# A change to a kernel

A Trainium2 kernel in Tile for eight cores. Each change is traced through the code before it is run; then its result is given, and at the end why.

## The inputs

From the reference program:

~~~python
kernel_name = 'mk_vit_tower_cls_d1_tok_img1024_r4_96278c'
~~~

The reference program's inputs, by name, type and shape, before any split over the cores:

~~~text
x: bfloat16 [64, 3, 96, 96]
cls_tok: bfloat16 [1, 1, 256]
L0_tok_W_lin: bfloat16 [256, 768]
L0_tok_b_lin: bfloat16 [256]
L0_tok_class_token: bfloat16 [1, 1, 256]
L0_tok_position_embeddings: bfloat16 [1, 37, 256]
L0_attn_w_qkv: bfloat16 [768, 256]
L0_attn_w_proj: bfloat16 [256, 256]
L0_attn_b_proj: bfloat16 [256]
L0_attn_w_dwc: bfloat16 [256, 3]
L0_attn_b_dwc: bfloat16 [256]
L0_ffn_gate_w: bfloat16 [8, 256]
L0_ffn_gate_b: bfloat16 [8]
L0_ffn_rms_w: bfloat16 [8]
L0_ffn_w1: bfloat16 [8, 256, 512]
L0_ffn_b1: bfloat16 [8, 512]
L0_ffn_w2: bfloat16 [8, 512, 256]
L0_ffn_b2: bfloat16 [8, 256]
~~~

## The kernel

This version passes the check below.

~~~python
import numpy as np
import ml_dtypes
from contextlib import ExitStack
from concourse import mybir
BF = mybir.dt.bfloat16
F32 = mybir.dt.float32
ALU = mybir.AluOpType
ACTF = mybir.ActivationFunctionType
AX = mybir.AxisListType
NG = 2
GI = 4
NT = 38
GT = GI * NT
TT = 76
D = 256
E = 8
H = 512
def input_shard_spec():
    return {"x": (("core_a", "core_b", "hbm"), None, None, None)}
def const_table():
    t = np.zeros((128, 344), np.float32)
    t[:, 0:128] = np.eye(128)
    t[:, 128:136] = np.kron(np.eye(8), np.ones((16, 1)))
    t[:, 136:264] = np.kron(np.eye(8), np.ones((16, 16)))
    t[0:NT, 264] = 1
    t[64:64 + NT, 265] = 1
    sel = np.zeros((40, 2, NT), np.float32)
    sel[0, :, 0] = 1
    sel[1, :, 1] = 1
    for j in range(1, NT):
        sel[j + 1, :, j] = 1
    sel[39, :, 2:] = 1
    t[0:40, 266:342] = sel.reshape(40, TT)
    return t.astype(ml_dtypes.bfloat16)
def kernel(tc, ins, outs):
    nc = tc.nc
    out = outs[0]
    with ExitStack() as ctx:
        cst = ctx.enter_context(tc.sbuf_pool(name="cst", bufs=1))
        gp = ctx.enter_context(tc.sbuf_pool(name="gp", bufs=2))
        wk = ctx.enter_context(tc.sbuf_pool(name="wk", bufs=4))
        php = ctx.enter_context(tc.psum_pool(name="php", bufs=2))
        pf = ctx.enter_context(tc.psum_pool(name="pf", bufs=3))
        pe = ctx.enter_context(tc.psum_pool(name="pe", bufs=2))
        py = ctx.enter_context(tc.psum_pool(name="py", bufs=1))
        x_rows = ins["x"].rearrange("i c (h p) w -> (i c h) (p w)", p=16)
        xs = [cst.tile([72, 1536], BF, name=f"xs{g}") for g in range(NG)]
        ct = cst.tile([128, 344], BF, name="ct")
        wlin = cst.tile([128, 2, 768], BF, name="wlin")
        wqkv = cst.tile([128, 6, D], BF, name="wqkv")
        wproj = cst.tile([128, 2, D], BF, name="wproj")
        crow = cst.tile([40, D], BF, name="crow")
        ctd = nc.inline_tensor(const_table(), name="const_table")
        nc.sync.dma_start(out=xs[0][:], in_=x_rows[0:72, :])
        nc.scalar.dma_start(out=ct[:], in_=ctd[:, :])
        nc.scalar.dma_start(out=wlin[:], in_=ins["L0_tok_W_lin"].rearrange("(a p) f -> p a f", p=128))
        nc.sync.dma_start(out=crow[0:1, :], in_=ins["cls_tok"].rearrange("a b d -> (a b) d"))
        nc.sync.dma_start(out=crow[1:2, :], in_=ins["L0_tok_class_token"].rearrange("a b d -> (a b) d"))
        nc.gpsimd.dma_start(out=crow[2:39, :], in_=ins["L0_tok_position_embeddings"].rearrange("a b d -> (a b) d"))
        nc.gpsimd.dma_start(out=crow[39:40, :], in_=ins["L0_tok_b_lin"].rearrange("(a d) -> a d", a=1))
        nc.sync.dma_start(out=wqkv[:], in_=ins["L0_attn_w_qkv"].rearrange("(a p) f -> p a f", p=128))
        nc.sync.dma_start(out=xs[1][:], in_=x_rows[72:144, :])
        nc.sync.dma_start(out=wproj[:], in_=ins["L0_attn_w_proj"].rearrange("(a p) f -> p a f", p=128))
        ident, hb8, bm, par, sel = ct[:, 0:128], ct[:, 128:136], ct[:, 136:264], ct[:, 264:266], ct[0:40, 266:342]
        nc.scalar.preload_act_table(ACTF.Gelu)
        mhalf = cst.tile([128, 2], F32, name="mhalf")
        ebase = cst.tile([128, 2, 8], F32, name="ebase")
        ones = cst.tile([128, 128], BF, name="ones")
        zero = cst.tile([128, 128], BF, name="zero")
        nc.vector.memset(zero[:], 0.0)
        nc.vector.memset(ones[:], 1.0)
        nc.vector.memset(mhalf[:], -0.5)
        eps6 = cst.tile([128, 1], F32, name="eps6")
        nc.vector.memset(eps6[:], 1e-6)
        nc.vector.memset(ebase[:], float(np.e))
        warm = cst.tile([128, 2], F32, name="warm")
        nc.gpsimd.tensor_tensor(warm[:], ebase[:, 0, 0:2], mhalf[:], ALU.pow)
        wdwc = cst.tile([128, 2, 3], BF, name="wdwc")
        bdwc = cst.tile([128, 2], BF, name="bdwc")
        bproj = cst.tile([1, D], BF, name="bproj")
        gatew = cst.tile([8, D], BF, name="gatew")
        gateb = cst.tile([1, 8], BF, name="gateb")
        rmsw = cst.tile([1, 8], BF, name="rmsw")
        b1r = cst.tile([8, H], BF, name="b1r")
        b2r = cst.tile([8, D], BF, name="b2r")
        with nc.allow_non_contiguous_dma("small parameter columns"):
            nc.gpsimd.dma_start(out=wdwc[:], in_=ins["L0_attn_w_dwc"].rearrange("(a p) t -> p a t", p=128))
            nc.gpsimd.dma_start(out=bdwc[:], in_=ins["L0_attn_b_dwc"].rearrange("(a p) -> p a", p=128))
        nc.gpsimd.dma_start(out=bproj[:], in_=ins["L0_attn_b_proj"].rearrange("(a d) -> a d", a=1))
        nc.gpsimd.dma_start(out=b1r[:], in_=ins["L0_ffn_b1"][:, :])
        nc.gpsimd.dma_start(out=b2r[:], in_=ins["L0_ffn_b2"][:, :])
        nc.gpsimd.dma_start(out=gatew[:], in_=ins["L0_ffn_gate_w"][:, :])
        nc.gpsimd.dma_start(out=gateb[:], in_=ins["L0_ffn_gate_b"].rearrange("(a d) -> a d", a=1))
        nc.gpsimd.dma_start(out=rmsw[:], in_=ins["L0_ffn_rms_w"].rearrange("(a d) -> a d", a=1))
        w1 = [cst.tile([128, 2, H], BF, name=f"w1_{e}") for e in range(E)]
        w2 = [cst.tile([128, 4, D], BF, name=f"w2_{e}") for e in range(E)]
        for e in range(E):
            nc.sync.dma_start(out=w1[e][:], in_=ins["L0_ffn_w1"][e].rearrange("(p a) h -> p a h", a=2))
            nc.sync.dma_start(out=w2[e][:], in_=ins["L0_ffn_w2"][e].rearrange("(p a) d -> p a d", a=4))
        xT = [cst.tile([128, 6, GI, NT], BF, name=f"xT{g}") for g in range(NG)]
        xhT = [cst.tile([128, 2, GI, 64], BF, name=f"xhT{g}") for g in range(NG)]
        k3 = [cst.tile([128, 2, GI, 64], BF, name=f"k3{g}") for g in range(NG)]
        aL = [cst.tile([128, 2, GI, NT], BF, name=f"aL{g}") for g in range(NG)]
        aR = [cst.tile([128, 2, GI, NT], BF, name=f"aR{g}") for g in range(NG)]
        for g in range(NG):
            nc.vector.memset(xT[g][:, :, :, 0:2], 0.0)
        for g in range(NG):
            nc.gpsimd.memset(xhT[g][:, :, :, NT:64], 0.0)
            nc.gpsimd.memset(k3[g][:, :, :, NT:64], 1.0)
            nc.gpsimd.memset(aL[g][:], 0.0)
            nc.gpsimd.memset(aR[g][:], 0.0)
        wlT = cst.tile([128, 6, D], BF, name="wlT")
        wqT = cst.tile([128, 2, 768], BF, name="wqT")
        wpT = cst.tile([128, 2, D], BF, name="wpT")
        wpj = cst.tile([128, 3, 2, D], BF, name="wpj")
        taps = cst.tile([128, 2, 3], F32, name="taps")
        pconst = cst.tile([1, D], BF, name="pconst")
        gT = cst.tile([128, 2, 8], BF, name="gT")
        b1T = cst.tile([128, 4, 8], F32, name="b1T")
        rws = cst.tile([128, 8], F32, name="rws")
        S = [dict() for _ in range(NG)]
        def ps(shape, dt, name, tag):
            return (pe if tag == "pe" else pf).tile(shape, dt, name=name, tag=tag)
        def prep_lin():
            for c3 in range(2):
                wp = pe.tile([128, 3, D], BF, name="wp", tag="pe")
                for k in range(3):
                    for a in range(2):
                        ck = c3 + 2 * k
                        nc.tensor.transpose(wp[:, k, a * 128:(a + 1) * 128], wlin[:, a, ck * 128:(ck + 1) * 128], ident)
                wl = wlT[:].rearrange("p (k c) d -> p c k d", c=2)
                nc.scalar.copy(wl[:, c3], wp[:])
        def prep_qkv():
            for o0 in (2, 4, 0):
                wp = pe.tile([128, 2, D], BF, name="wp", tag="pe")
                for cc in range(2):
                    for o in range(2):
                        nc.tensor.transpose(wp[:, cc, o * 128:(o + 1) * 128],
                                            wqkv[:, o0 + o, cc * 128:(cc + 1) * 128], ident)
                nc.scalar.copy(wqT[:, :, o0 * 128:(o0 + 2) * 128], wp[:])
        def prep_proj():
            nc.gpsimd.tensor_copy(taps[:], wdwc[:])
            nc.gpsimd.tensor_scalar_add(taps[:, :, 1:2], taps[:, :, 1:2], 1.0)
            wp = pe.tile([128, 2, D], BF, name="wp", tag="pe")
            for cc in range(2):
                for o in range(2):
                    nc.tensor.transpose(wp[:, cc, o * 128:(o + 1) * 128], wproj[:, o, cc * 128:(cc + 1) * 128], ident)
            nc.scalar.copy(wpT[:], wp[:])
            for j in range(3):
                for cc in range(2):
                    if j == 1:
                        nc.scalar.activation(wpj[:, j, cc, :], wp[:, cc, :], ACTF.Copy, scale=taps[:, cc, j:j + 1])
                    else:
                        nc.gpsimd.tensor_scalar_mul(wpj[:, j, cc, :], wpT[:, cc, :], taps[:, cc, j:j + 1])
            crp = pe.tile([1, D], F32, name="crp", tag="pe")
            for cc in range(2):
                nc.tensor.matmul(crp[:], bdwc[:, cc:cc + 1], wpT[:, cc, :], start=(cc == 0), stop=False)
            nc.tensor.matmul(crp[:], ones[0:1, 0:1], bproj[:], start=False, stop=True)
            nc.scalar.copy(pconst[:], crp[:])
        def prep_small():
            sp = pf.tile([128, 6, 8], BF, name="sp", tag="pf")
            gv = gatew[:].rearrange("e (p a) -> e a p", a=2)
            bv = b1r[:].rearrange("e (p a) -> e a p", a=4)
            for a in range(2):
                nc.tensor.transpose(sp[:, a, :], gv[:, a, :], ident[0:8, 0:8])
            for a in range(4):
                nc.tensor.transpose(sp[:, 2 + a, :], bv[:, a, :], ident[0:8, 0:8])
            nc.scalar.copy(b1T[:], sp[:, 2:6, :])
            nc.scalar.copy(gT[:], sp[:, 0:2, :])
            rwp = pf.tile([128, 8], F32, name="rwp", tag="pf")
            nc.tensor.matmul(rwp[:], ones[0:1, :], rmsw[:], start=True, stop=True)
            nc.scalar.copy(rws[:], rwp[:])
        def layernorm(g, dst):
            h = S[g]["h"]
            st = wk.tile([TT, 2, 6], F32, name="st")
            mv = wk.tile([TT, 2, 2], F32, name="mv")
            ve = wk.tile([TT, 2], F32, name="ve")
            rs = wk.tile([TT, 2], F32, name="rs")
            nm = wk.tile([TT, 2], F32, name="nm")
            for i in range(2):
                nc.vector.bn_stats(st[:, i], h[:, i, :])
            for i in range(2):
                nc.vector.bn_aggr(mv[:, i], st[:, i])
            nc.vector.tensor_scalar_add(ve[:], mv[:, :, 1], 1e-5)
            nc.gpsimd.tensor_tensor(rs[:], ve[:], mhalf[0:TT, :], ALU.pow)
            nc.vector.scalar_tensor_tensor(nm[:], mv[:, :, 0], -1.0, rs[:], ALU.mult, ALU.mult)
            nc.scalar.activation(dst[:, 0, :], h[:, 0, :], ACTF.Identity, bias=nm[:, 0:1], scale=rs[:, 0:1])
            if g == 0:
                nc.vector.tensor_scalar(dst[:, 1, :], h[:, 1, :], mv[:, 1, 0:1], rs[:, 1:2], ALU.subtract, ALU.mult)
            else:
                nc.scalar.activation(dst[:, 1, :], h[:, 1, :], ACTF.Identity, bias=nm[:, 1:2], scale=rs[:, 1:2])
        def front(g):
            A = g == 0
            t1 = "pe" if A else "pf"
            xq = gp.tile([72, 2, 6, 128], BF, name="xq")
            for half in range(2):
                src = xs[g][:].rearrange("r (p w x) -> r w p x", p=16, w=6)[:, :, half * 8:half * 8 + 8, :]
                (nc.vector if A else nc.gpsimd).tensor_copy(xq[:, half].rearrange("r w (p x) -> r w p x", p=8), src)
            h = php.tile([TT, 2, D], F32, name="h")
            nc.tensor.matmul(h[:], zero[0:1, 0:TT], zero[0:1, 0:1].to_broadcast([1, 2 * D]), start=True, stop=False,
                             skip_group_check=True)
            S[g]["h"] = h
            yield
            for half in range(2):
                xp = pf.tile([128, 6, 72], BF, name="xp", tag="pf")
                for wx in range(6):
                    nc.tensor.transpose(xp[:, wx, :], xq[:, half, wx, :], ident[0:72, 0:72])
                for c in range(3):
                    dst = xT[g][:, c * 2 + half, :, 2:NT].rearrange("p i (h w) -> p i h w", h=6)
                    srcp = xp[:].rearrange("p w (i c h) -> p c i h w", i=GI, c=3)[:, c]
                    if c == 1 or g == 1:
                        nc.scalar.copy(dst, srcp)
                    else:
                        nc.vector.tensor_copy(dst, srcp)
            yield
            xTf = xT[g][:].rearrange("p k i t -> p k (i t)")
            for half in range(2):
                for i in range(2):
                    for k in (half, half + 2, half + 4):
                        nc.tensor.matmul(h[:, i, :], xTf[:, k, i * TT:(i + 1) * TT], wlT[:, k, :], start=False,
                                         stop=False, skip_group_check=True)
            for i in range(2):
                nc.tensor.matmul(h[:, i, :], sel, crow[:], start=False, stop=True, skip_group_check=True)
            yield
            xh = gp.tile([TT, 2, D], BF, name="xh")
            layernorm(g, xh)
            yield
            lnT = ps([128, 2, GT], BF, "lnT", t1)
            for i in range(2):
                for cc in range(2):
                    nc.tensor.transpose(lnT[:, cc, i * TT:(i + 1) * TT], xh[:, i, cc * 128:(cc + 1) * 128],
                                        ident[0:TT, 0:TT])
            for i in range(2):
                (nc.vector.tensor_copy if i == 0 and A else nc.scalar.copy)(
                    xhT[g][:, :, 2 * i:2 * i + 2, 0:NT],
                    lnT[:, :, i * TT:(i + 1) * TT].rearrange("p c (i t) -> p c i t", t=NT))
            yield
            kp = ps([128, 2, GT], F32, "kp", t1)
            for hf in range(2):
                for cc in range(2):
                    nc.tensor.matmul(kp[:, hf, :], wqT[:, cc, 256 + hf * 128:256 + (hf + 1) * 128],
                                     xhT[g][:, cc, :, 0:NT], start=(cc == 0), stop=(cc == 1))
            k1 = gp.tile([128, 2, GT], BF, name="k1")
            k2 = gp.tile([128, 2, GT], BF, name="k2")
            nc.scalar.activation(k1[:], kp[:], ACTF.Relu)
            nc.scalar.activation(k2[:], k1[:], ACTF.Square, bias=eps6[:, 0:1])
            nc.vector.scalar_tensor_tensor(k3[g][:, :, :, 0:NT].rearrange("p c i t -> p (c i) t"),
                                           k1[:].rearrange("p c (i t) -> p (c i) t", t=NT), 1e-6,
                                           k2[:].rearrange("p c (i t) -> p (c i) t", t=NT), ALU.add, ALU.mult)
            vp = pf.tile([128, 2, D], F32, name="vp", tag="pf")
            for pr in range(2):
                for cc in range(2):
                    nc.tensor.matmul(vp[:, pr, :], xhT[g][:, cc, 2 * pr:2 * pr + 2, :].rearrange("p i t -> p (i t)"),
                                     wqT[:, cc, 512:768], start=(cc == 0), stop=(cc == 1))
            vS = gp.tile([128, 2, D], BF, name="vS")
            nc.scalar.copy(vS[:], vp[:])
            yield
            qp = pf.tile([128, 2, GT], F32, name="qp", tag="pf")
            for hf in range(2):
                for cc in range(2):
                    nc.tensor.matmul(qp[:, hf, :], wqT[:, cc, hf * 128:(hf + 1) * 128],
                                     xhT[g][:, cc, :, 0:NT], start=(cc == 0), stop=(cc == 1))
            q1 = gp.tile([128, 2, GT], BF, name="q1")
            q2 = gp.tile([128, 2, GT], BF, name="q2")
            q3 = gp.tile([128, 2, GT], BF, name="q3")
            nc.scalar.activation(q1[:], qp[:], ACTF.Relu)
            nc.gpsimd.tensor_scalar_add(q1[:], q1[:], 1e-6)
            nc.gpsimd.tensor_tensor(q2[:], q1[:], q1[:], ALU.mult)
            nc.gpsimd.tensor_tensor(q3[:], q2[:], q1[:], ALU.mult)
            yield
            kn = gp.tile([128, 2, 2, 128], BF, name="kn")
            for pr in range(2):
                tp = ps([128, 2, 136], F32, "tp", t1)
                for hf in range(2):
                    nc.tensor.matmul(tp[:, hf, :], k3[g][:, hf, 2 * pr:2 * pr + 2, :].rearrange("p i t -> p (i t)"),
                                     ct[:, 0:136], start=True, stop=True)
                rk = wk.tile([128, 2, 8], F32, name="rk")
                nc.vector.reciprocal(rk[:], tp[:, :, 128:136])
                nc.vector.tensor_tensor(kn[:, pr].rearrange("p c (h d) -> p c h d", d=16),
                                        tp[:, :, 0:128].rearrange("p c (h d) -> p c h d", d=16),
                                        rk[:].unsqueeze(3).to_broadcast([128, 2, 8, 16]), ALU.mult)
            yield
            ksp = pf.tile([128, 2, 2, 2], F32, name="ksp", tag="pf")
            for pr in range(2):
                for hf in range(2):
                    nc.tensor.matmul(ksp[:, hf, pr, :], kn[:, pr, hf, :], par, start=True, stop=True)
            ks = gp.tile([128, 2, GI], F32, name="ks")
            nc.vector.tensor_scalar_add(ks[:], ksp[:].rearrange("p c a b -> p c (a b)"), 1e-6)
            kvm = gp.tile([128, 2, 4, 128], BF, name="kvm")
            for pa in range(2):
                b = pa * 64
                kvp = ps([128, 4, 128], F32, "kvp", t1)
                for pr in range(2):
                    for hf in range(2):
                        nc.tensor.matmul(kvp[:, pr * 2 + hf, :], kn[b:b + NT, pr, hf, :],
                                         vS[b:b + NT, pr, hf * 128:(hf + 1) * 128], start=True, stop=True)
                nc.vector.tensor_tensor(kvm[:, pa], kvp[:], bm.unsqueeze(1).to_broadcast([128, 4, 128]), ALU.mult)
            yield
            qk = gp.tile([128, 2, GT], BF, name="qk")
            nc.vector.tensor_tensor(qk[:].rearrange("p c (i t) -> p (c i) t", t=NT),
                                    q3[:].rearrange("p c (i t) -> p (c i) t", t=NT),
                                    ks[:].rearrange("p c i -> p (c i)").unsqueeze(2).to_broadcast([128, 2 * GI, NT]),
                                    ALU.mult)
            dn = pf.tile([TT, 2, 16], F32, name="dn", tag="pf")
            for i in range(2):
                for hf in range(2):
                    nc.tensor.matmul(dn[:, i, hf * 8:hf * 8 + 8], qk[:, hf, i * TT:(i + 1) * TT], hb8, start=True,
                                     stop=True)
            zr = wk.tile([TT, 2, 16], F32, name="zr")
            zE = gp.tile([TT, 2, D], BF, name="zE")
            nc.vector.reciprocal(zr[:], dn[:])
            nc.gpsimd.tensor_copy(zE[:].rearrange("p i (h d) -> p (i h) d", d=16),
                                  zr[:].rearrange("p i h -> p (i h)").unsqueeze(2).to_broadcast([TT, 32, 16]))
            op = ps([128, 2, GT], F32, "op", t1)
            for hf in range(2):
                for im in range(GI):
                    nc.tensor.matmul(op[:, hf, im * NT:(im + 1) * NT], kvm[:, im % 2, (im // 2) * 2 + hf, :],
                                     q3[:, hf, im * NT:(im + 1) * NT], start=True, stop=True)
            oS = gp.tile([128, 2, GT], F32, name="oS")
            nc.scalar.copy(oS[:], op[:])
            zp = pf.tile([128, 2, GT], BF, name="zp", tag="pf")
            for i in range(2):
                for hf in range(2):
                    nc.tensor.transpose(zp[:, hf, i * TT:(i + 1) * TT], zE[:, i, hf * 128:(hf + 1) * 128],
                                        ident[0:TT, 0:TT])
            yield
            att = gp.tile([128, 2, GT], BF, name="att")
            for hf in range(2):
                nc.vector.tensor_tensor(att[:, hf], oS[:, hf], zp[:, hf], ALU.mult)
            a4 = att[:].rearrange("p c (i t) -> p c i t", t=NT)
            for hf in range(2):
                nc.scalar.copy(aL[g][:, hf, :, 1:NT], a4[:, hf, :, 0:NT - 1])
                nc.gpsimd.tensor_copy(aR[g][:, hf, :, 0:NT - 1], a4[:, hf, :, 1:NT])
            yield
            for i in range(2):
                nc.tensor.matmul(h[:, i, :], ones[0:1, 0:TT], pconst[:], start=False, stop=False, skip_group_check=True)
            parts = (att[:], aL[g][:].rearrange("p c i t -> p c (i t)"), aR[g][:].rearrange("p c i t -> p c (i t)"))
            for hf in range(2):
                for j, part in ((1, parts[0]), (0, parts[1]), (2, parts[2])):
                    for i in range(2):
                        nc.tensor.matmul(h[:, i, :], part[:, hf, i * TT:(i + 1) * TT], wpj[:, j, hf, :], start=False,
                                         stop=(hf == 1 and j == 2), skip_group_check=True)
            yield
            xh2 = gp.tile([TT, 2, D], BF, name="xh2")
            x2T = gp.tile([128, 2, GT], BF, name="x2T")
            S[g]["x2T"] = x2T
            layernorm(g, xh2)
            yield
            lnT2 = ps([128, 2, GT], BF, "lnT2", t1)
            for i in range(2):
                for cc in range(2):
                    nc.tensor.transpose(lnT2[:, cc, i * TT:(i + 1) * TT],
                                        xh2[:, i, :].rearrange("t (p a) -> t a p", a=2)[:, cc, :], ident[0:TT, 0:TT])
                (nc.vector.tensor_copy if i or not A else nc.scalar.copy)(
                    x2T[:, :, i * TT:(i + 1) * TT], lnT2[:, :, i * TT:(i + 1) * TT])
        def gate(g):
            h1 = gp.tile([TT, 2, D], F32, name="h1")
            nc.vector.tensor_copy(h1[:], S[g]["h"][:])
            S[g]["h1"] = h1
            x2T = S[g]["x2T"]
            lgp = pf.tile([TT, 2, 8], F32, name="lgp", tag="pf")
            for i in range(2):
                nc.tensor.matmul(lgp[:, i, :], ones[0:1, 0:TT], gateb[:], start=True, stop=False)
                for cc in range(2):
                    nc.tensor.matmul(lgp[:, i, :], x2T[:, cc, i * TT:(i + 1) * TT], gT[:, cc, :], start=False,
                                     stop=(cc == 1))
            lg = gp.tile([TT, 2, 8], F32, name="lg")
            lr = gp.tile([TT, 2, 8], F32, name="lr")
            ms = gp.tile([TT, 2], F32, name="ms")
            mx = gp.tile([TT, 2], F32, name="mx")
            ng = gp.tile([TT, 2], F32, name="ng")
            bc = [TT, 2, 8]
            nc.vector.tensor_copy(lg[:], lgp[:])
            nc.vector.tensor_tensor(lr[:], lg[:], lg[:], ALU.mult)
            nc.vector.tensor_reduce(ms[:], lr[:], AX.X, ALU.add)
            nc.vector.tensor_scalar(ms[:], ms[:], 0.125, 1.1920929e-07, ALU.mult, ALU.add)
            nc.gpsimd.tensor_tensor(ms[:], ms[:], mhalf[0:TT, :], ALU.pow)
            nc.vector.tensor_tensor(lg[:], lg[:], rws[0:TT, :].unsqueeze(1).to_broadcast(bc), ALU.mult)
            nc.vector.tensor_tensor(lr[:], lg[:], ms[:].unsqueeze(2).to_broadcast(bc), ALU.mult)
            nc.vector.tensor_reduce(mx[:], lr[:], AX.X, ALU.max)
            nc.vector.tensor_tensor(lr[:], lr[:], mx[:].unsqueeze(2).to_broadcast(bc), ALU.subtract)
            nc.vector.tensor_scalar(lr[:], lr[:], 2.0, None, ALU.mult)
            nc.gpsimd.tensor_tensor(lr[:], ebase[0:TT], lr[:], ALU.pow)
            nc.vector.tensor_reduce(ng[:], lr[:], AX.X, ALU.add)
            nc.vector.tensor_scalar(ng[:], ng[:], 1e-6, 1.0, ALU.mult, ALU.add)
            nc.vector.reciprocal(ng[:], ng[:])
            S[g]["ng"] = ng
        def experts(g):
            x2T = S[g]["x2T"]
            yp = py.tile([128, 2, GT], F32, name="yp")
            nc.tensor.matmul(yp[:], zero[0:1, :], ones[0:1, 0:1].to_broadcast([1, 2 * GT]), start=True, stop=False,
                             skip_group_check=True)
            for a in range(2):
                nc.tensor.matmul(yp[:, a, :], b2r[:, a * 128:(a + 1) * 128], ones[0:8, 0:1].to_broadcast([8, GT]),
                                 start=False, stop=False, skip_group_check=True)
            pend = []
            def second(e, hc, ht):
                for j in range(2):
                    for a in range(2):
                        nc.tensor.matmul(yp[:, a, :], w2[e][:, hc + j, a * 128:(a + 1) * 128], ht[:, j, :],
                                         start=False, stop=(e == E - 1 and hc + j == 3), skip_group_check=True)
            for e in range(E):
                w1v = w1[e][:].rearrange("p a (h c) -> p a c h", c=4)
                for hc in (0, 2):
                    fp = pe.tile([128, 2, GT], F32, name="fp", tag="pe")
                    ht = wk.tile([128, 2, GT], BF, name="ht", bufs=6)
                    for j in range(2):
                        for cc in range(2):
                            nc.tensor.matmul(fp[:, j, :], w1v[:, cc, hc + j, :], x2T[:, cc, :], start=(cc == 0),
                                             stop=(cc == 1))
                    for j in range(2):
                        nc.scalar.activation(ht[:, j, :], fp[:, j, :], ACTF.Gelu, bias=b1T[:, hc + j, e:e + 1])
                    pend.append((e, hc, ht))
                    if len(pend) > 2:
                        second(*pend.pop(0))
            for p in pend:
                second(*p)
            S[g]["yp"] = yp
        every = [cst.tile([TT, 8, 2, D], BF, name=f"every{g}") for g in range(NG)]
        of = out.rearrange("(r i) t d -> r (i t) d", r=8)
        def combine(g):
            yp, ng, h1 = S[g]["yp"], S[g]["ng"], S[g]["h1"]
            yS = gp.tile([128, 2, GT], BF, name="yS")
            nc.scalar.copy(yS[:, 0, :], yp[:, 0, :])
            nc.vector.tensor_copy(yS[:, 1, :], yp[:, 1, :])
            o = gp.tile([TT, 2, D], BF, name="o")
            tp = pf.tile([TT, 2, D], BF, name="tpo", tag="pf")
            for i in range(2):
                for a in range(2):
                    nc.tensor.transpose(tp[:, i, a * 128:(a + 1) * 128], yS[:, a, i * TT:(i + 1) * TT], ident)
                nc.vector.scalar_tensor_tensor(o[:, i, :], tp[:, i, :], ng[:, i:i + 1], h1[:, i, :], ALU.mult, ALU.add)
            with tc.collective(replica_groups=[list(range(8))], shared_outs=[every[g][:]], sems=1) as cc:
                (recv,) = cc.sems
                inc = cc.remote_dma_broadcast_einops(every[g][:], o[:], remote_sem=recv, repeat="R p i f -> S p R i f")
                cc.wait_inc(recv, inc, acquire=[every[g][:]])
            for i in range(2):
                t0 = g * GT + i * TT
                nc.sync.dma_start(out=of[:, t0:t0 + TT, :].rearrange("r p d -> p r d"), in_=every[g][:, :, i, :])
        fa, fb = front(0), front(1)
        def step(f, n=1):
            for _ in range(n):
                next(f, None)
        step(fa)
        prep_lin()
        step(fa, 2)
        prep_qkv()
        step(fa)
        step(fb, 2)
        step(fa)
        prep_proj()
        step(fa)
        step(fb)
        step(fa, 2)
        step(fb)
        for _ in range(10):
            step(fa)
            step(fb)
        step(fb, 10)
        prep_small()
        gate(0)
        experts(0)
        gate(1)
        combine(0)
        experts(1)
        combine(1)
~~~

## The check

Each version is built for the chip and then run in the instruction-level simulator with its race detector on. The run must end, and the outputs must be finite and agree with the reference within bounds. A version can fail by a data race, a semaphore race, a deadlock, NaN or inf, wrong values, a read of memory that it has not written, or a refusal by the build. The simulator fills memory that was never written with NaN and refuses most reads of bytes that still belong to an earlier tile. Tile gives a tile its slot at its first write; tiles of one tag take their slots in the order in which the code first writes them, while other ready work may be reordered; a deadlock over slots is found when the kernel is built.

## Change 1, to the kernel above

~~~diff
--- before.py
+++ after.py
@@ -7,6 +7,7 @@
 ALU = mybir.AluOpType
 ACTF = mybir.ActivationFunctionType
 AX = mybir.AxisListType
+ET = mybir.EngineType
 NG = 2
 GI = 4
 NT = 38
@@ -170,19 +171,23 @@
             rwp = pf.tile([128, 8], F32, name="rwp", tag="pf")
             nc.tensor.matmul(rwp[:], ones[0:1, :], rmsw[:], start=True, stop=True)
             nc.scalar.copy(rws[:], rwp[:])
-        def layernorm(g, dst):
+        def ln_stats(g):
             h = S[g]["h"]
             st = wk.tile([TT, 2, 6], F32, name="st")
             mv = wk.tile([TT, 2, 2], F32, name="mv")
             ve = wk.tile([TT, 2], F32, name="ve")
             rs = wk.tile([TT, 2], F32, name="rs")
-            nm = wk.tile([TT, 2], F32, name="nm")
             for i in range(2):
                 nc.vector.bn_stats(st[:, i], h[:, i, :])
             for i in range(2):
                 nc.vector.bn_aggr(mv[:, i], st[:, i])
             nc.vector.tensor_scalar_add(ve[:], mv[:, :, 1], 1e-5)
             nc.gpsimd.tensor_tensor(rs[:], ve[:], mhalf[0:TT, :], ALU.pow)
+            S[g]["ln"] = (mv, rs)
+        def ln_apply(g, dst):
+            h = S[g]["h"]
+            mv, rs = S[g]["ln"]
+            nm = wk.tile([TT, 2], F32, name="nm")
             nc.vector.scalar_tensor_tensor(nm[:], mv[:, :, 0], -1.0, rs[:], ALU.mult, ALU.mult)
             nc.scalar.activation(dst[:, 0, :], h[:, 0, :], ACTF.Identity, bias=nm[:, 0:1], scale=rs[:, 0:1])
             if g == 0:
@@ -212,7 +217,7 @@
                         nc.scalar.copy(dst, srcp)
                     else:
                         nc.vector.tensor_copy(dst, srcp)
-            yield
+                yield
             xTf = xT[g][:].rearrange("p k i t -> p k (i t)")
             for half in range(2):
                 for i in range(2):
@@ -223,7 +228,9 @@
                 nc.tensor.matmul(h[:, i, :], sel, crow[:], start=False, stop=True, skip_group_check=True)
             yield
             xh = gp.tile([TT, 2, D], BF, name="xh")
-            layernorm(g, xh)
+            ln_stats(g)
+            yield
+            ln_apply(g, xh)
             yield
             lnT = ps([128, 2, GT], BF, "lnT", t1)
             for i in range(2):
@@ -244,29 +251,27 @@
             k2 = gp.tile([128, 2, GT], BF, name="k2")
             nc.scalar.activation(k1[:], kp[:], ACTF.Relu)
             nc.scalar.activation(k2[:], k1[:], ACTF.Square, bias=eps6[:, 0:1])
+            vp = pf.tile([128, 2, D], F32, name="vp", tag="pf")
+            for pr in range(2):
+                for cc in range(2):
+                    nc.tensor.matmul(vp[:, pr, :], xhT[g][:, cc, 2 * pr:2 * pr + 2, :].rearrange("p i t -> p (i t)"),
+                                     wqT[:, cc, 512:768], start=(cc == 0), stop=(cc == 1))
+            qp = pf.tile([128, 2, GT], F32, name="qp", tag="pf")
+            for hf in range(2):
+                for cc in range(2):
+                    nc.tensor.matmul(qp[:, hf, :], wqT[:, cc, hf * 128:(hf + 1) * 128],
+                                     xhT[g][:, cc, :, 0:NT], start=(cc == 0), stop=(cc == 1))
+            yield
             nc.vector.scalar_tensor_tensor(k3[g][:, :, :, 0:NT].rearrange("p c i t -> p (c i) t"),
                                            k1[:].rearrange("p c (i t) -> p (c i) t", t=NT), 1e-6,
                                            k2[:].rearrange("p c (i t) -> p (c i) t", t=NT), ALU.add, ALU.mult)
-            vp = pf.tile([128, 2, D], F32, name="vp", tag="pf")
-            for pr in range(2):
-                for cc in range(2):
-                    nc.tensor.matmul(vp[:, pr, :], xhT[g][:, cc, 2 * pr:2 * pr + 2, :].rearrange("p i t -> p (i t)"),
-                                     wqT[:, cc, 512:768], start=(cc == 0), stop=(cc == 1))
             vS = gp.tile([128, 2, D], BF, name="vS")
             nc.scalar.copy(vS[:], vp[:])
-            yield
-            qp = pf.tile([128, 2, GT], F32, name="qp", tag="pf")
-            for hf in range(2):
-                for cc in range(2):
-                    nc.tensor.matmul(qp[:, hf, :], wqT[:, cc, hf * 128:(hf + 1) * 128],
-                                     xhT[g][:, cc, :, 0:NT], start=(cc == 0), stop=(cc == 1))
             q1 = gp.tile([128, 2, GT], BF, name="q1")
             q2 = gp.tile([128, 2, GT], BF, name="q2")
             q3 = gp.tile([128, 2, GT], BF, name="q3")
             nc.scalar.activation(q1[:], qp[:], ACTF.Relu)
-            nc.gpsimd.tensor_scalar_add(q1[:], q1[:], 1e-6)
-            nc.gpsimd.tensor_tensor(q2[:], q1[:], q1[:], ALU.mult)
-            nc.gpsimd.tensor_tensor(q3[:], q2[:], q1[:], ALU.mult)
+            nc.scalar.activation(q2[:], q1[:], ACTF.Square, bias=eps6[:, 0:1])
             yield
             kn = gp.tile([128, 2, 2, 128], BF, name="kn")
             for pr in range(2):
@@ -279,6 +284,7 @@
                 nc.vector.tensor_tensor(kn[:, pr].rearrange("p c (h d) -> p c h d", d=16),
                                         tp[:, :, 0:128].rearrange("p c (h d) -> p c h d", d=16),
                                         rk[:].unsqueeze(3).to_broadcast([128, 2, 8, 16]), ALU.mult)
+            nc.vector.scalar_tensor_tensor(q3[:], q1[:], 1e-6, q2[:], ALU.add, ALU.mult)
             yield
             ksp = pf.tile([128, 2, 2, 2], F32, name="ksp", tag="pf")
             for pr in range(2):
@@ -306,18 +312,19 @@
                 for hf in range(2):
                     nc.tensor.matmul(dn[:, i, hf * 8:hf * 8 + 8], qk[:, hf, i * TT:(i + 1) * TT], hb8, start=True,
                                      stop=True)
+            op = ps([128, 2, GT], F32, "op", t1)
+            for hf in range(2):
+                for im in range(GI):
+                    nc.tensor.matmul(op[:, hf, im * NT:(im + 1) * NT], kvm[:, im % 2, (im // 2) * 2 + hf, :],
+                                     q3[:, hf, im * NT:(im + 1) * NT], start=True, stop=True)
+            oS = gp.tile([128, 2, GT], F32, name="oS")
+            nc.scalar.copy(oS[:], op[:])
             zr = wk.tile([TT, 2, 16], F32, name="zr")
             zE = gp.tile([TT, 2, D], BF, name="zE")
             nc.vector.reciprocal(zr[:], dn[:])
             nc.gpsimd.tensor_copy(zE[:].rearrange("p i (h d) -> p (i h) d", d=16),
                                   zr[:].rearrange("p i h -> p (i h)").unsqueeze(2).to_broadcast([TT, 32, 16]))
-            op = ps([128, 2, GT], F32, "op", t1)
-            for hf in range(2):
-                for im in range(GI):
-                    nc.tensor.matmul(op[:, hf, im * NT:(im + 1) * NT], kvm[:, im % 2, (im // 2) * 2 + hf, :],
-                                     q3[:, hf, im * NT:(im + 1) * NT], start=True, stop=True)
-            oS = gp.tile([128, 2, GT], F32, name="oS")
-            nc.scalar.copy(oS[:], op[:])
+            yield
             zp = pf.tile([128, 2, GT], BF, name="zp", tag="pf")
             for i in range(2):
                 for hf in range(2):
@@ -344,7 +351,9 @@
             xh2 = gp.tile([TT, 2, D], BF, name="xh2")
             x2T = gp.tile([128, 2, GT], BF, name="x2T")
             S[g]["x2T"] = x2T
-            layernorm(g, xh2)
+            ln_stats(g)
+            yield
+            ln_apply(g, xh2)
             yield
             lnT2 = ps([128, 2, GT], BF, "lnT2", t1)
             for i in range(2):
@@ -390,6 +399,7 @@
             yp = py.tile([128, 2, GT], F32, name="yp")
             nc.tensor.matmul(yp[:], zero[0:1, :], ones[0:1, 0:1].to_broadcast([1, 2 * GT]), start=True, stop=False,
                              skip_group_check=True)
+            S[g]["yp"] = yp
             for a in range(2):
                 nc.tensor.matmul(yp[:, a, :], b2r[:, a * 128:(a + 1) * 128], ones[0:8, 0:1].to_broadcast([8, GT]),
                                  start=False, stop=False, skip_group_check=True)
@@ -413,9 +423,9 @@
                     pend.append((e, hc, ht))
                     if len(pend) > 2:
                         second(*pend.pop(0))
+                    yield
             for p in pend:
                 second(*p)
-            S[g]["yp"] = yp
         every = [cst.tile([TT, 8, 2, D], BF, name=f"every{g}") for g in range(NG)]
         of = out.rearrange("(r i) t d -> r (i t) d", r=8)
         def combine(g):
@@ -440,26 +450,38 @@
         def step(f, n=1):
             for _ in range(n):
                 next(f, None)
-        step(fa)
-        prep_lin()
-        step(fa, 2)
-        prep_qkv()
-        step(fa)
-        step(fb, 2)
-        step(fa)
-        prep_proj()
-        step(fa)
-        step(fb)
-        step(fa, 2)
-        step(fb)
-        for _ in range(10):
+        with tc.manual_schedule(engines={ET.PE, ET.Activation, ET.DVE, ET.Pool}):
             step(fa)
+            prep_lin()
+            step(fa, 2)
+            step(fa)
+            prep_qkv()
             step(fb)
-        step(fb, 10)
-        prep_small()
-        gate(0)
-        experts(0)
-        gate(1)
-        combine(0)
-        experts(1)
-        combine(1)
+            step(fa)
+            step(fb, 2)
+            step(fa)
+            step(fa)
+            prep_proj()
+            step(fb)
+            for _ in range(11):
+                step(fa)
+                step(fb)
+            ea, eb = experts(0), experts(1)
+            prep_small()
+            step(fa, 9)
+            for k in range(16):
+                step(ea)
+                if k % 2 == 1:
+                    step(fb)
+                if k == 12:
+                    gate(0)
+            step(ea)
+            step(fb, 9)
+            for k in range(16):
+                step(eb)
+                if k == 1:
+                    combine(0)
+                if k == 6:
+                    gate(1)
+            step(eb)
+            combine(1)
~~~

### Trace

1. The hunks, in the diff's order.
 - `ET` is added as an alias.
 - `layernorm` splits into `ln_stats` (st, mv, ve, rs; leaves `S[g]["ln"]`) and `ln_apply` (nm, dst).
 - The `yield` after the image transposes moves into the `half` loop.
 - The first layernorm is cut by a yield.
 - `vp` and `qp` matmuls (tag pf) are issued with `kp`. A yield follows, then k3, vS, q1 and q2. The Pool cube becomes an ACT `Square` with `eps6`.
 - q3 becomes a vector `scalar_tensor_tensor` after kn.
 - `op`/`oS` move ahead of zr/zE, and a yield is added before `zp`.
 - The second layernorm is cut the same way.
 - `experts` becomes a generator with `S[g]["yp"]` set early and one yield per (e, hc).
 - The driver is rewritten inside `tc.manual_schedule` for PE, Activation, DVE and Pool. `combine(0)` and `gate(1)` are now called within the steps of `experts(1)`.

2. Segments of `front`, counted by yields: 1 xq and h seed; 2 and 3 the halves; 4 the h matmuls; 5 stats; 6 apply; 7 xhT; 8 kp/vp/qp; 9 k3/vS/q1/q2; 10 kn and q3; 11 ks, kvm; 12 qk, dn, op, zE; 13 zp; 14 att, aL, aR; 15 the projection matmuls; 16 stats; 17 apply; 18 lnT2 and x2T, then the end.

3. Driver by hand. The calls give a1, prep_lin, a2, a3, a4, prep_qkv, b1, a5, b2, b3, a6, a7, prep_proj, b4. Then 11 trips: trip 1 is a8, b5; trip 6 is a13, b10; trip 11 is a18, b15. Is any weight read before it is written? wlT comes from prep_lin before a4, and wqT from prep_qkv before a8. wpj and pconst come before a15, and `prep_small` before the first expert step. `step(fa, 9)` finds nothing left. All of these close.

4. Names across yields. `mv, rs = S[g]["ln"]` is filled at 5 and read at 6, then refilled at 16 for 17. The wk pool has 4 buffers each for `mv` and `rs`. Between a5 and a6 no further mv is written, and b5's falls between a8 and a9. At most two are live, so this closes.

5. q arithmetic. `q1` stays relu(q). `q2` is (1·q1 + 1e-6)², and `(q1 + 1e-6) * q2` is the same cube as before. The operands of q3 are SBUF bf16 [128, 2, 152] from partition 0, and `eps6` is [128,1] fp32, written by a memset. Legal, and equal up to rounding. q3 is written at 10 and first read at 12.

6. Do the pf slots (3) cycle under fixed order? Trip 1: a8 takes vp and qp, both read at a9; b5 and b6 take none. Trip 3: b7 takes lnT for g=1 and reads it in b7. Trip 4: a11 takes ksp, read in a11, then kvp in pe. Then b8 takes kp, vp, qp, all three slots; kp is freed by `nc.scalar.activation(k1[:], kp[:], ACTF.Relu)` in the same segment. Trip 5: a12 writes dn into kp's slot and reads it in a12; b9 reads vp and qp. Trip 6: a13 takes zp, which a14 reads; b10 takes tp twice, with two slots available. The later b11 to b13 hold at most dn, op and zp, each with its reader in that segment or the next. No cycle here.

7. pe slots (2). For g=0, lnT, kp, tp, kvp and op are each read in their own segment. Each wp is consumed within its prep call, before a8. In `experts`, fp is read by the Gelu pair in the same step. This closes too.

8. `experts(0)`: eight experts times two hc give 16 yields, and the 17th `step(ea)` runs the pending `second` calls. b16, b17 and b18 run at k = 1, 3, 5, so x2T of group 1 exists before eb begins. `gate(0)` at k=12 copies h of group 0, whose last matmul was a15. ht has 6 buffers. With up to 3 in `pend` and readers popped each step, that suffices.

9. Is yp released before the second yp? `py = ctx.enter_context(tc.psum_pool(name="py", bufs=1))` is unchanged, and php 2 + pf 3 + pe 2 + py 1 fill the 8 banks. yp is [128, 2, 152] fp32, 1216 bytes, so one bank. yp(0) is written throughout `experts(0)`. Its readers are only `nc.scalar.copy(yS[:, 0, :], yp[:, 0, :])` and `nc.vector.tensor_copy(yS[:, 1, :], yp[:, 1, :])` in `combine(0)`.

10. In the passing code `combine(0)` preceded `experts(1)`. Now the loop on eb runs k=0: `step(eb)` calls `py.tile` and issues `nc.tensor.matmul(yp[:], zero[0:1, :], ...)`, the first write of yp(1). Next k=1: `step(eb)`, and only after it `combine(0)`. The slot for yp(1) is needed two expert steps before the reads of yp(0) appear.

11. Could those reads still go ahead? Nothing on DVE in eb's steps 0 and 1 stands before its copy, and `ng` and `h1` are not its inputs. ACT decides. Its order within the manual block has eb step 0's `nc.scalar.activation(ht[:, j, :], fp[:, j, :], ACTF.Gelu, ...)` and step 1's before the yS copy. Those Gelus need fp, written by PE matmuls that follow the yp(1) seed matmul on PE. The seed needs the only py slot, which needs the ACT copy finished. The ring is PE seed(1) → release of yp(0) → ACT copy → ACT Gelu of eb step 0 → PE fp matmul → PE seed(1).

12. Does anything break the ring? A free scheduler could hoist the ready yS copy over the Gelus, but `manual_schedule(engines={ET.PE, ET.Activation, ET.DVE, ET.Pool})` names both engines in the ring. Its implementation is not printed; the name and the deliberate interleaving indicate that issue follows code order. Setting `S[g]["yp"] = yp` early changes no allocation, since `combine(0)` reads `S[0]["yp"]`, which is still the old tile.

13. Remaining places. `gate(1)` at k=6 comes before `combine(1)`, and its h1 and ng are second buffers of gp. In `combine(0)`, tpo uses pf with free slots. The collective is unchanged apart from its position; its PE, ACT and DVE inputs would be fine if reached.

14. Weighing: arithmetic, new operands and first reads close. The one finding is certain on code order: a second yp is requested from a one-slot pool while one of the first tile's readers comes later on ACT, behind work that depends on the second. Such a slot cycle is found when the kernel is built, ahead of any value or race check. The forecast is a deadlock over the py slot. The doubt left is how the manual block treats order.

Verdict before the run: it deadlocks (chance of passing: 6 in 100).

### Result

The version deadlocked.

~~~text
concourse.bass_interp.DeadlockException: Deadlock detected!
Tile yp_901 (needed by I-902, InstMatmult from kernel.py::400) is waiting for a slot of tag 'yp' (without tag= or offset=, a tile's tag is its name) of pool 'py' (bufs=1); all of that tag's slots are held by yp_654.
If the tiles on a line above must be live at the same time, raise bufs= for their tag or give some of them another tag.
Core 0, ins I-903, InstMatmult from kernel.py::404 deadlocked waiting for instruction I-902, InstMatmult from kernel.py::400 to start in instruction I-903
Core 0, ins I-904, InstMatmult from kernel.py::404 deadlocked waiting for instruction I-902, InstMatmult from kernel.py::400 to start in instruction I-904
Core 0, ins I-904, InstMatmult from kernel.py::404 deadlocked waiting for instruction I-903, InstMatmult from kernel.py::404 to start in instruction I-904
Core 0, ins I-907, InstMatmult from kernel.py::419 deadlocked waiting for instruction I-904, InstMatmult from kernel.py::404 to start in instruction I-907
Core 0, ins I-908, InstMatmult from kernel.py::419 deadlocked waiting for instruction I-907, InstMatmult from kernel.py::419 to start in instruction I-908
Core 0, ins I-909, InstMatmult from kernel.py::419 deadlocked waiting for instruction I-908, InstMatmult from kernel.py::419 to start in instruction I-909
Core 0, ins I-911, InstActivation from kernel.py::422 deadlocked waiting for instruction I-908, InstMatmult from kernel.py::419 to complete in instruction I-911
Core 0, ins I-911, InstActivation from kernel.py::422 deadlocked waiting for instruction I-910, InstMatmult from kernels/t
~~~

## Trying a fix

Steps 9 to 12 found it: yp_901 (I-902, line 400) needs the slot of yp_654, whose two yS copies wait in combine(0) behind the Gelu I-911. The copies must be issued before yp(1), so they move to the end of experts; combine(0) stays interleaved.

~~~diff
--- before.py
+++ after.py
@@ -427,11 +427,12 @@
             for p in pend:
                 second(*p)
+            yS = gp.tile([128, 2, GT], BF, name="yS")
+            nc.scalar.copy(yS[:, 0, :], yp[:, 0, :])
+            nc.vector.tensor_copy(yS[:, 1, :], yp[:, 1, :])
+            S[g]["yS"] = yS
         every = [cst.tile([TT, 8, 2, D], BF, name=f"every{g}") for g in range(NG)]
         of = out.rearrange("(r i) t d -> r (i t) d", r=8)
         def combine(g):
-            yp, ng, h1 = S[g]["yp"], S[g]["ng"], S[g]["h1"]
-            yS = gp.tile([128, 2, GT], BF, name="yS")
-            nc.scalar.copy(yS[:, 0, :], yp[:, 0, :])
-            nc.vector.tensor_copy(yS[:, 1, :], yp[:, 1, :])
+            yS, ng, h1 = S[g]["yS"], S[g]["ng"], S[g]["h1"]
             o = gp.tile([TT, 2, D], BF, name="o")
             tp = pf.tile([TT, 2, D], BF, name="tpo", tag="pf")
~~~

The 17th step(ea) issues both copies after the last accumulation and before the first step(eb), so yp(1) waits only on earlier work. yS has two gp buffers for two groups, and no space is added. The first message may have hidden a fault in combine(0) or gate(1), notably the collective inside the manual block; pf slots there have their readers issued in time. Success is likely. Chance of passing: 86 in 100.

The patched version passed the check.

The check passes, so the run confirms the slot cycle and its cure; the patched version was not run on a chip. The patch adds no hold beyond code order and gives up the yS copies' place inside eb's steps. "The copies must be issued before yp(1)" is too broad: with the scalar copy issued there, nothing from eb stands ahead of the vector copy. The early `S[g]["yp"] = yp` now has no reader.

## Why change 1 failed

A slot is free again only when its tile's last access, here a read, has finished. In a fixed order, no such reader may stand behind work that waits for that slot. The first half comes from the message and `bufs=1`; that the manual block keeps code order had been read from its name, and the runs agree with it. Before the change `combine(0)` stood ahead of `experts(1)` and no manual block fixed the order, so both readers could be issued before the second seed.

On a chip. The build stops while the instructions are being ordered, so no program exists and nothing reaches a chip.

The trace in hindsight. The forecast was right. Steps 9 to 11 decided it. The result bears out the assumption of steps 12 and 14 that the manual block keeps code order, which step 12 had rested on the block's name, and the patched version agrees: with the copies issued earlier, the same block builds and passes.

One statement in step 6 is false: "The later b11 to b13 hold at most dn, op and zp". For group 1 `t1` is `pf`, so b11 takes `ksp` and two `kvp` tiles from `pf`. Each is read within b11, so the step's conclusion that no cycle arises there is unaffected.

To carry over. When a change under `manual_schedule` interleaves two passes that share a `bufs=1` tag, check that every reader of the first tile is issued before the second tile's first write, or at least not behind work that depends on that write.
